# A change to a kernel

A Trainium2 kernel in raw Bass for eight cores. Each change is traced through the code before it is run; then its result is given, and at the end why.

## The inputs

From the reference program:

~~~python
kernel_name = 'mk_conv_preact_d2_conv_nhwc256_b5a441'
_drawn_inputs = setup_inputs
def setup_inputs(seed: int = 0):
    np.random.seed(seed)
    _w = jnp.asarray
    def _rec_inputs():
        import jax
        import jax.numpy as jnp
        _gk = jax.random.key(seed)
        x = -8.268e-05 + 0.9999 * jax.random.normal(jax.random.fold_in(_gk, 1), (16, 112, 112, 256), jnp.float32)
        return x
    x = _rec_inputs()
    def _L0_conv_setup():
        import jax, jax.numpy as jnp
        import numpy as np
        @jax.custom_vjp
        def ste_sign(x):
            return jnp.where(x >= 0, jnp.ones((), x.dtype), -jnp.ones((), x.dtype))
        def _ste_fwd(x):
            return (ste_sign(x), x)
        def _ste_bwd(x, g):
            return (g * (jnp.abs(x) <= 1).astype(g.dtype),)
        ste_sign.defvjp(_ste_fwd, _ste_bwd)
        key = jax.random.key(seed)
        k1, k2 = jax.random.split(key)
        x = jax.random.normal(k1, (16, 112, 112, 256), dtype=jnp.float32)
        kernel = jax.random.normal(k2, (3, 3, 256, 1), dtype=jnp.float32) * 0.1
        return {'x': x, 'kernel': kernel}
    _L0_conv_all = _L0_conv_setup()
    _L0_conv_in = {k: v for k, v in _L0_conv_all.items() if k in ('kernel', )}
    del _L0_conv_all
    def _L1_conv_setup():
        import jax, jax.numpy as jnp
        import numpy as np
        @jax.custom_vjp
        def ste_sign(x):
            return jnp.where(x >= 0, jnp.ones((), x.dtype), -jnp.ones((), x.dtype))
        def _ste_fwd(x):
            return (ste_sign(x), x)
        def _ste_bwd(x, g):
            return (g * (jnp.abs(x) <= 1).astype(g.dtype),)
        ste_sign.defvjp(_ste_fwd, _ste_bwd)
        key = jax.random.key(seed)
        k1, k2 = jax.random.split(key)
        x = jax.random.normal(k1, (16, 112, 112, 256), dtype=jnp.float32)
        kernel = jax.random.normal(k2, (3, 3, 256, 1), dtype=jnp.float32) * 0.1
        return {'x': x, 'kernel': kernel}
    _L1_conv_all = _L1_conv_setup()
    _L1_conv_in = {k: v for k, v in _L1_conv_all.items() if k in ('kernel', )}
    del _L1_conv_all
    return {
        "x": x,
        "L0_conv_kernel": _L0_conv_in["kernel"],
        "L1_conv_kernel": _L1_conv_in["kernel"],
    }
def setup_inputs(seed=0):
    import zlib
    import numpy as np
    out = dict(_drawn_inputs(seed))
    spreads = {}
    factors = {}
    for name, (base, spread) in spreads.items():
        noise = np.random.default_rng([zlib.crc32(name.encode()), seed]).standard_normal(out[name].shape)
        drawn = base * np.exp(spread * noise) if base else spread * noise
        out[name] = jnp.asarray(drawn.astype(out[name].dtype))
    for name, factor in factors.items():
        out[name] = (out[name] * factor).astype(out[name].dtype)
    return out
~~~

## The kernel

This version passes the check below.

~~~python
from contextlib import ExitStack
import numpy as np
import concourse.bass as bass
from concourse import mybir
from concourse.bass_utils import run_bass_kernel_spmd
ALU = mybir.AluOpType
ACT = mybir.ActivationFunctionType
AXES = mybir.AxisListType
F32 = mybir.dt.float32
BF16 = mybir.dt.bfloat16
FP8 = mybir.dt.float8e4
U32 = mybir.dt.uint32
BYTE = mybir.dt.uint8
NCORES = 8
N, H, W, C = 16, 112, 112, 256
GROUP = 8
CC = C // NCORES
GROUPS = CC // GROUP
ITEMS = GROUPS * N
LAYERS = 2
TAPS = 3
M = 128
PITCH = H + 1
BAND_ROW = TAPS * PITCH
LAYER_BANDS = GROUP * BAND_ROW
GROUP_BANDS = LAYERS * LAYER_BANDS
FIRST_BANDS = LAYER_BANDS + M - PITCH
REGION = GROUP_BANDS + M - PITCH + 1
ROW_W = M + REGION
BAND_RING = 2
COPIES = 28
PAIR = 2
PAIRS = ITEMS // PAIR
GROUP_PAIRS = N // PAIR
BUFFERS = 15
FETCHED = 8
SLOTS = 2
SLOT_PITCH = 256
MEAN1_AT = PAIR * W
MEANS0_AT = MEAN1_AT + PAIR
HALVES = 2
HALF = GROUP // HALVES
BANK_CHANNELS = 512 // SLOT_PITCH
MEANS_CHANNEL = GROUP - BANK_CHANNELS
PARTS = tuple(range(c, c + BANK_CHANNELS) for c in range(0, GROUP, BANK_CHANNELS))
PLACE_AHEAD, STORE_ROWS_AHEAD = 5, 4
FIRST_LOAD_BANDS_PAIR = 2
WARM_UP = (26, 6, 5)
LAST_WARM_UP = 4
WARM_W = 512
RING = 2
SUMS = 8
CONSTANTS = 11
FIRST_ONES = 5
DVE_SUMMED = (1, 3, 5)
EDGE_SUMS, NEXT_SUMS = 3, 4
FIRST_FILLS = 4
AVERAGERS = 2
GAPS = 3
DMA = 16
STEEP = 2.0 ** 120
def twice(half_word):
    return float(np.array([half_word << 16 | half_word], np.uint32).view(np.float32)[0])
def sign_conv_kernel(nc, x, k, out):
    band_rows = nc.dram_tensor("band_rows", [COPIES, GROUPS, ROW_W], BYTE, kind="Internal").ap()
    with ExitStack() as ctx:
        def sb(name, shape, dt):
            return ctx.enter_context(nc.sbuf_tensor(name, shape, dt))
        def sem(name):
            return ctx.enter_context(nc.semaphore(name))
        pairs = sb("pairs", [H, BUFFERS, GROUP, PAIR, W], F32)
        bands = sb("bands", [H + 1, BAND_RING, REGION], FP8)
        signs = [sb(f"signs{layer}", [H + 1, RING, GROUP, PAIR, W + 2], BF16) for layer in range(LAYERS)]
        unread = [sb(f"unread{layer}", [H, RING, GROUP, W], BF16) for layer in range(LAYERS)]
        pair_sums = sb("pair_sums", [H, SUMS, 2 * PAIR], F32)
        means = sb("means", [H, SLOTS, PAIR], F32)
        conv_sums = sb("conv_sums", [H, SUMS, PAIR], F32)
        compared = sb("compared", [H, GROUP, W], BF16)
        steep = sb("steep", [H, GROUP, W], BF16)
        averager = sb("averager", [H, H], F32)
        minus_averager = sb("minus_averager", [H, H], F32)
        idle = sb("idle", [H, WARM_W], BF16)
        probe = sb("probe", [H, 1], BF16)
        row_taps = sb("row_taps", [COPIES, GROUPS, GROUP, LAYERS, TAPS, TAPS], F32)
        rows = sb("rows", [COPIES, ROW_W], FP8)
        first_tap_sums = sb("first_tap_sums", [1, 3, GROUP, LAYERS, TAPS], F32)
        first_sums = sb("first_sums", [1, LAYERS, GROUP, TAPS, PITCH], FP8)
        last_half_sums = sb("last_half_sums", [H, PAIR], F32)
        taps = sb("taps", [LAYERS * CC, TAPS, TAPS], F32)
        tap_sums = sb("tap_sums", [LAYERS * CC, 3, TAPS], F32)
        sum_rows = sb("sum_rows", [LAYERS * CC, BAND_ROW + 1], FP8)
        slots = ctx.enter_context(nc.psum_tensor("slots", [M, SLOTS, GROUP, SLOT_PITCH], F32))
        idle_set = sem("idle_set")
        rows_cleared = sem("rows_cleared")
        constants_set = sem("constants_set")
        first_tap_sums_ready = sem("first_tap_sums_ready")
        first_sums_set = sem("first_sums_set")
        first_sums0_filled = sem("first_sums0_filled")
        row_taps_loaded = sem("row_taps_loaded")
        row_taps_signed = sem("row_taps_signed")
        taps_placed = sem("taps_placed")
        taps_loaded = sem("taps_loaded")
        taps_signed = sem("taps_signed")
        tap_sums_ready = sem("tap_sums_ready")
        sum_rows_ready = sem("sum_rows_ready")
        rows_stored = sem("rows_stored")
        layer1_loaded = sem("layer1_loaded")
        bands_loaded = [sem(f"bands_loaded{g}") for g in range(GROUPS)]
        loaded = [sem(f"loaded{b}") for b in range(BUFFERS)]
        stored = [sem(f"stored{b}") for b in range(BUFFERS)]
        image_sum_ready = sem("image_sum_ready")
        dve_sum_ready = sem("dve_sum_ready")
        conv_sum_ready = sem("conv_sum_ready")
        own_mean0_ready = sem("own_mean0_ready")
        last_half_total_ready = sem("last_half_total_ready")
        totals_ready = sem("totals_ready")
        means_ready = sem("means_ready")
        means_taken = sem("means_taken")
        compared_ready = sem("compared_ready")
        steep_ready = sem("steep_ready")
        first_sign0_ready = sem("first_sign0_ready")
        sign0_ready = sem("sign0_ready")
        conv0_ready = sem("conv0_ready")
        last_half_ready = sem("last_half_ready")
        sign1_ready = sem("sign1_ready")
        conv1_ready = sem("conv1_ready")
        added = sem("added")
        def pair(p):
            return pairs[:, p % BUFFERS, :, :, :]
        def item(i):
            return pairs[:, i // PAIR % BUFFERS, :, i % PAIR, :]
        def channels_of(half):
            return slice(half * HALF, (half + 1) * HALF)
        def slot_of(i):
            j = i % PAIR
            return slots[0:H, i // PAIR % SLOTS, :, j * W:(j + 1) * W]
        def means1_and_carried(p):
            return slots[0:H, p % SLOTS, MEANS_CHANNEL, MEAN1_AT:MEANS0_AT + PAIR]
        def means1(p):
            return slots[0:H, p % SLOTS, MEANS_CHANNEL, MEAN1_AT:MEANS0_AT]
        def carried(p):
            return slots[0:H, p % SLOTS, MEANS_CHANNEL, MEANS0_AT:MEANS0_AT + PAIR]
        def minus_mean1(i):
            at = MEAN1_AT + i % PAIR
            return slots[0:H, i // PAIR % SLOTS, MEANS_CHANNEL, at:at + 1]
        def own_mean0(i):
            return slots[0:H, i // PAIR, i % PAIR * BANK_CHANNELS, MEANS0_AT:MEANS0_AT + 1]
        def minus_mean0(i):
            at = i % PAIR
            return means[:, i // PAIR % SLOTS, at:at + 1]
        def image_sums(p):
            return pair_sums[:, (p - SLOTS) % SUMS, PAIR:2 * PAIR]
        def image_sum(i):
            return image_sums(i // PAIR)[:, i % PAIR:i % PAIR + 1]
        def sign_of(layer, i, channels):
            return signs[layer][0:H, i // PAIR % RING, channels, i % PAIR, 1:W + 1]
        def act_summed(i):
            return sum(1 for before in range(i + 1) if before not in DVE_SUMMED)
        def pieces(p):
            return {PAIRS - 1: GROUP // BANK_CHANNELS, PAIRS - 2: HALVES}.get(p, 1)
        def place_pair(g):
            return GROUP_PAIRS * (g - 1) - PLACE_AHEAD
        def store_rows_pair(g):
            return GROUP_PAIRS * (g - 1) - STORE_ROWS_AHEAD
        def load_bands_pair(g):
            return GROUP_PAIRS * (g - 1) if g >= BAND_RING else FIRST_LOAD_BANDS_PAIR
        def place_taps(g):
            row = rows[:, M:M + GROUP_BANDS].rearrange("r (l c d t) -> r l c d t", l=LAYERS, d=TAPS, t=PITCH)
            for dy in range(TAPS):
                nc.vector.tensor_scalar(row[:, :, :, :, TAPS - 1 - dy],
                                        row_taps[:, g, :, :, dy, :].rearrange("r c l d -> r l c d"),
                                        -4.0, None, ALU.mult, saturate=False).then_inc(taps_placed, 1)
        def store_rows(queue, g):
            queue.wait_ge(taps_placed, TAPS * (g + 1))
            queue.dma_start(band_rows[:, g, :], rows[:, :].bitcast(BYTE)).then_inc(rows_stored, DMA)
        def load_bands(queue, g, first, end, signal, partitions=range(0, H, COPIES)):
            for h in partitions:
                src = bass.AP(band_rows.tensor, g * ROW_W + M + 1 - h + first,
                              [[GROUPS * ROW_W - 1, COPIES], [1, end - first]])
                queue.dma_start(bands[h:h + COPIES, g % BAND_RING, first:end].bitcast(BYTE), src).then_inc(signal, DMA)
        def load_first_sums(queue, first, end, signal):
            flat = first_sums[:, :, :, :, :].rearrange("p l c d t -> p (l c d t)")
            queue.dma_start(bands[H:H + 1, 0, first:end].bitcast(BYTE), flat[:, first:end].bitcast(BYTE)).then_inc(signal, DMA)
        def load_sums(queue, g):
            for layer in range(LAYERS):
                channel = layer * CC + g * GROUP
                where = bands[H:H + 1, g % BAND_RING, layer * LAYER_BANDS:(layer + 1) * LAYER_BANDS]
                queue.dma_start(where.bitcast(BYTE).rearrange("p (c t) -> p c t", c=GROUP),
                                sum_rows[channel:channel + GROUP, 0:BAND_ROW].bitcast(BYTE)
                                ).then_inc(bands_loaded[g], DMA)
        block = ctx.enter_context(nc.Block())
        @block.sync
        def _(sp):
            def load(p):
                if p >= BUFFERS:
                    sp.wait_ge(stored[p % BUFFERS], p // BUFFERS * DMA)
                sp.dma_start(pair(p), x[p]).then_inc(loaded[p % BUFFERS], DMA)
            def store(p, channels):
                sp.dma_start(out[p, :, channels, :, :], pair(p)[:, channels, :, :]).then_inc(stored[p % BUFFERS], DMA)
            sp.dma_start(row_taps[:, :, :, :, :, :].rearrange("r g c l a b -> r (g c l a b)"),
                         bass.AP(k.tensor, 0, [[0, COPIES], [1, CC * LAYERS * TAPS * TAPS]])
                         ).then_inc(row_taps_loaded, DMA)
            load(0)
            sp.wait_ge(constants_set, GAPS)
            sp.wait_ge(rows_stored, DMA)
            load_bands(sp, 0, 0, FIRST_BANDS, bands_loaded[0], range(0, H // 2, COPIES))
            sp.wait_ge(first_sums_set, NEXT_SUMS)
            sp.wait_ge(first_sums0_filled, 1)
            load_first_sums(sp, 0, FIRST_BANDS, bands_loaded[0])
            load(1)
            load(2)
            load_bands(sp, 0, FIRST_BANDS, REGION - 1, layer1_loaded)
            sp.wait_ge(first_sums_set, NEXT_SUMS + 1)
            load_first_sums(sp, FIRST_BANDS, GROUP_BANDS, layer1_loaded)
            for p in range(3, FETCHED):
                load(p)
            store_rows(sp, 1)
            for p in range(PAIRS):
                if p + FETCHED < PAIRS:
                    load(p + FETCHED)
                for piece in range(pieces(p)):
                    size = GROUP // pieces(p)
                    sp.wait_ge(added, len(PARTS) * p + len(PARTS) // pieces(p) * (piece + 1))
                    store(p, slice(piece * size, (piece + 1) * size))
                for g in range(1, GROUPS):
                    if g >= BAND_RING and p == store_rows_pair(g):
                        store_rows(sp, g)
                    if p == load_bands_pair(g):
                        sp.wait_ge(rows_stored, DMA * (g + 1))
                        if g >= BAND_RING:
                            sp.wait_ge(conv1_ready, len(PARTS) * GROUP_PAIRS * (g - 1))
                        load_bands(sp, g, 0, REGION - 1, bands_loaded[g])
                        load_sums(sp, g)
            for b in range(BUFFERS):
                sp.wait_ge(stored[b], sum(pieces(p) for p in range(PAIRS) if p % BUFFERS == b) * DMA)
        @block.gpsimd
        def _(pool):
            mean = 1.0 / (H * W * GROUP)
            fills = [(averager[:, :], mean), (minus_averager[:, :], -mean),
                     (bands[96:H + 1, :, GROUP_BANDS:].bitcast(F32), 0.0),
                     (signs[0][96:H + 1, 1, :, :, :].bitcast(F32), twice(0xBF80))]
            fills += [(signs[0][96:H + 1, 0, :, :, :].bitcast(F32), twice(0xBF80))]
            fills += [(signs[1][96:H + 1, r, :, :, :].bitcast(F32), twice(0x3F80)) for r in range(RING)]
            fills += [(signs[layer][0:H, :, :, :, edge:edge + 1], beside)
                      for layer, beside in enumerate((-0.5, 0.5)) for edge in (0, W + 1)]
            for count, (where, value) in enumerate(fills):
                if count == FIRST_FILLS:
                    pool.wait_ge(taps_placed, TAPS)
                    pool.wait_ge(first_sums_set, EDGE_SUMS)
                if count:
                    pool.wait_ge(constants_set, count)
                nc.gpsimd.memset(where, value).then_inc(constants_set, 1)
            def clip0(i):
                nc.gpsimd.tensor_scalar(sign_of(0, i, slice(0, GROUP)), (compared if i % PAIR else steep)[:, :, :],
                                        0.0, -1.0, ALU.min, ALU.max).then_inc(sign0_ready, 1)
            def total(p):
                pool.wait_ge(conv_sum_ready, PAIR * (p + 1))
                if p >= SUMS:
                    pool.wait_ge(means_ready, p - SUMS + 1)
                where, first = pair_sums[:, p % SUMS, 0:PAIR], conv_sums[:, p % SUMS, :]
                if p == PAIRS - 1:
                    nc.gpsimd.tensor_tensor(where, image_sums(p), last_half_sums[:, :], ALU.add
                                            ).then_inc(last_half_total_ready, 1)
                    pool.wait_ge(last_half_total_ready, 1)
                    pool.wait_ge(conv_sum_ready, PAIR * (p + 1) + PAIR)
                    nc.gpsimd.tensor_tensor(where, where, first, ALU.add).then_inc(totals_ready, 1)
                else:
                    nc.gpsimd.tensor_tensor(where, image_sums(p), first, ALU.add).then_inc(totals_ready, 1)
            total(0)
            for p in range(PAIRS - 1):
                if p + SLOTS < PAIRS:
                    even, odd = (p + SLOTS) * PAIR, (p + SLOTS) * PAIR + 1
                    pool.wait_ge(means_taken, p + 1)
                    if p:
                        pool.wait_ge(sign0_ready, PAIR * p)
                    nc.gpsimd.tensor_scalar(steep[:, :, :], item(even), minus_mean0(even), STEEP,
                                            ALU.add, ALU.mult).then_inc(steep_ready, 1)
                    pool.wait_ge(conv0_ready, p + 1)
                    pool.wait_ge(steep_ready, p + 1)
                    clip0(even)
                    pool.wait_ge(compared_ready, p + 1)
                    clip0(odd)
                total(p + 1)
        @block.scalar
        def _(act):
            def sum_image(i):
                p = i // PAIR
                if i % PAIR == 0:
                    act.wait_ge(loaded[p % BUFFERS], (p // BUFFERS + 1) * DMA)
                if p >= SUMS:
                    act.wait_ge(totals_ready, p - SUMS + 1)
                count = act_summed(i) - 1
                if count >= RING:
                    act.wait_ge(image_sum_ready, count - RING + 1)
                nc.scalar.activation(unread[0][:, count % RING, :, :], item(i), ACT.Copy, scale=-1.0,
                                     accum_out=image_sum(i)).then_inc(image_sum_ready, 1)
            def sum_conv(i):
                p = i // PAIR
                act.wait_ge(conv0_ready, p + 1)
                if p >= SUMS:
                    act.wait_ge(totals_ready, p - SUMS + 1)
                if i >= RING:
                    act.wait_ge(conv_sum_ready, i - RING + 1)
                nc.scalar.activation(unread[1][:, i % RING, :, :], slot_of(i), ACT.Copy,
                                     accum_out=conv_sums[:, p % SUMS, i % PAIR:i % PAIR + 1]).then_inc(conv_sum_ready, 1)
            def sum_last_conv():
                p = PAIRS - 1
                act.wait_ge(totals_ready, p - SUMS + 1)
                for half in range(HALVES):
                    if half:
                        act.wait_ge(conv0_ready, p + 1)
                    else:
                        act.wait_ge(last_half_ready, 1)
                    channels = channels_of(half)
                    for j in range(PAIR):
                        sums = conv_sums[:, p % SUMS, j:j + 1] if half else last_half_sums[:, j:j + 1]
                        act.wait_ge(conv_sum_ready, (p + half) * PAIR + j - RING + 1)
                        nc.scalar.activation(unread[1][:, j, channels, :], slot_of(p * PAIR + j)[:, channels, :], ACT.Copy,
                                             accum_out=sums).then_inc(conv_sum_ready, 1)
            def compare(i):
                p = i // PAIR - SLOTS
                act.wait_ge(means_taken, p + 1)
                if p:
                    act.wait_ge(sign0_ready, PAIR * p)
                nc.scalar.activation(compared[:, :, :], item(i), ACT.Sign, bias=minus_mean0(i)).then_inc(compared_ready, 1)
            for layer in range(LAYERS):
                act.dma_start(taps[layer * CC:(layer + 1) * CC, :, :], k[:, layer, :, :]).then_inc(taps_loaded, DMA)
            act.wait_ge(idle_set, 1)
            nc.scalar.activation(probe[:, :], idle[:, 0:1], ACT.Sign)
            store_rows(act, 0)
            act.wait_ge(first_tap_sums_ready, 3)
            nc.scalar.activation(first_sums[:, 0, :, :, 1:H - 1],
                                 first_tap_sums[:, 2, :, 0, :].unsqueeze(3).broadcast_to([1, GROUP, TAPS, H - 2]),
                                 ACT.Copy, scale=2.0, saturate=False).then_inc(first_sums0_filled, 1)
            act.wait_ge(constants_set, GAPS)
            act.wait_ge(rows_stored, DMA)
            load_bands(act, 0, 0, FIRST_BANDS, bands_loaded[0], range(H // 2, H, COPIES))
            for i in range(SLOTS * PAIR):
                if i not in DVE_SUMMED:
                    sum_image(i)
            def sum_images(first, end):
                for i in range(first, min(end, ITEMS)):
                    if i not in DVE_SUMMED:
                        sum_image(i)
            summed = SLOTS * PAIR
            for p in range(PAIRS):
                if p == PAIRS - 1:
                    sum_last_conv()
                else:
                    for j in range(PAIR):
                        sum_conv(p * PAIR + j)
                sum_images(summed, summed + PAIR)
                summed += PAIR
                if p + SLOTS < PAIRS:
                    compare((p + SLOTS) * PAIR + 1)
                if p == 1:
                    sum_images(summed, summed + PAIR)
                    summed += PAIR
        @block.vector
        def _(dve):
            nc.vector.memset(idle[:, :].bitcast(U32), 0).then_inc(idle_set, 1)
            nc.vector.memset(rows[:, :].bitcast(U32), 0).then_inc(rows_cleared, 1)
            dve.wait_ge(row_taps_loaded, DMA)
            nc.vector.tensor_scalar(row_taps[:, 0, :, :, :, :], row_taps[:, 0, :, :, :, :], 0.0, 0.5, ALU.is_ge, ALU.subtract
                                    ).then_inc(row_taps_signed, 1)
            dve.wait_ge(rows_cleared, 1)
            dve.wait_ge(row_taps_signed, 1)
            place_taps(0)
            own_taps = row_taps[0:1, 0, :, :, :, :]
            upper, lower, whole = (first_tap_sums[:, s, :, :, :] for s in range(3))
            nc.vector.tensor_tensor(upper, own_taps[:, :, :, 0, :], own_taps[:, :, :, 1, :], ALU.add
                                    ).then_inc(first_tap_sums_ready, 1)
            nc.vector.tensor_tensor(lower, own_taps[:, :, :, 1, :], own_taps[:, :, :, 2, :], ALU.add
                                    ).then_inc(first_tap_sums_ready, 1)
            dve.wait_ge(first_tap_sums_ready, 2)
            nc.vector.tensor_tensor(whole, upper, own_taps[:, :, :, 2, :], ALU.add).then_inc(first_tap_sums_ready, 1)
            by_channel = first_sums[:, :, :, :, :].rearrange("p l c d t -> p c l d t")
            nc.vector.tensor_scalar(by_channel[:, :, :, :, 0], lower, 2.0, None, ALU.mult,
                                    saturate=False).then_inc(first_sums_set, 1)
            for column in (H - 1, H):
                nc.vector.tensor_scalar(by_channel[:, :, :, :, column], upper, 2.0, None, ALU.mult,
                                        saturate=False).then_inc(first_sums_set, 1)
            dve.wait_ge(first_tap_sums_ready, 3)
            for first, end in ((0, 1), (1, GROUP)):
                nc.vector.tensor_scalar(first_sums[:, 1, first:end, :, 1:H - 1],
                                        whole[:, first:end, 1, :].unsqueeze(3).broadcast_to([1, end - first, TAPS, H - 2]),
                                        2.0, None, ALU.mult, saturate=False).then_inc(first_sums_set, 1)
            def sum_image(i):
                dve.wait_ge(loaded[i // PAIR], DMA)
                nc.vector.tensor_reduce(image_sum(i), item(i), AXES.XY, ALU.add, negate=True).then_inc(dve_sum_ready, 1)
            def sign0(i):
                dve.wait_ge(own_mean0_ready, i + 1)
                nc.vector.tensor_scalar(sign_of(0, i, slice(0, GROUP)), item(i), own_mean0(i), 1.0,
                                        ALU.is_ge, ALU.subtract).then_inc(first_sign0_ready, 1)
            sum_image(1)
            dve.wait_ge(constants_set, FIRST_ONES)
            sign0(0)
            sign0(1)
            dve.wait_ge(taps_loaded, LAYERS * DMA)
            nc.vector.tensor_scalar(taps[:, :, :], taps[:, :, :], 0.0, 0.5,
                                    ALU.is_ge, ALU.subtract).then_inc(taps_signed, 1)
            dve.wait_ge(taps_signed, 1)
            upper, lower, whole = (tap_sums[:, s, :] for s in range(3))
            nc.vector.tensor_tensor(upper, taps[:, 0, :], taps[:, 1, :], ALU.add).then_inc(tap_sums_ready, 1)
            nc.vector.tensor_tensor(lower, taps[:, 1, :], taps[:, 2, :], ALU.add).then_inc(tap_sums_ready, 1)
            dve.wait_ge(tap_sums_ready, 2)
            nc.vector.tensor_tensor(whole, upper, taps[:, 2, :], ALU.add).then_inc(tap_sums_ready, 1)
            dve.wait_ge(tap_sums_ready, 3)
            sums = sum_rows[:, 0:BAND_ROW].rearrange("c (d t) -> c d t", d=TAPS)
            nc.vector.tensor_scalar(sums, whole.unsqueeze(2).broadcast_to([LAYERS * CC, TAPS, PITCH]),
                                    2.0, None, ALU.mult, saturate=False).then_inc(sum_rows_ready, 1)
            dve.wait_ge(sum_rows_ready, 1)
            nc.vector.tensor_scalar(sums[:, :, 0], lower, 2.0, None, ALU.mult,
                                    saturate=False).then_inc(sum_rows_ready, 1)
            nc.vector.tensor_scalar(sums[:, :, H - 1], upper, 2.0, None, ALU.mult,
                                    saturate=False).then_inc(sum_rows_ready, 1)
            nc.vector.tensor_scalar(row_taps[:, 1:, :, :, :, :], row_taps[:, 1:, :, :, :, :], 0.0, 0.5, ALU.is_ge, ALU.subtract
                                    ).then_inc(row_taps_signed, 1)
            dve.wait_ge(row_taps_signed, 2)
            dve.wait_ge(rows_stored, DMA)
            place_taps(1)
            sum_image(3)
            sign0(2)
            sign0(3)
            sum_image(5)
            def take_means(p):
                dve.wait_ge(means_ready, p + 1)
                if p + SLOTS < PAIRS:
                    nc.vector.tensor_copy(means[:, p % SLOTS, :], carried(p)).then_inc(means_taken, 1)
            def bit1(p, half):
                if p >= RING:
                    dve.wait_ge(conv1_ready, len(PARTS) * (p - RING + 1))
                channels = channels_of(half)
                for i in range(p * PAIR, (p + 1) * PAIR):
                    nc.vector.scalar_tensor_tensor(sign_of(1, i, channels), slot_of(i)[:, channels, :], minus_mean1(i),
                                                   item(i)[:, channels, :], ALU.subtract, ALU.is_le).then_inc(sign1_ready, 1)
            def add(p, part):
                dve.wait_ge(conv1_ready, len(PARTS) * p + part + 1)
                channels = slice(PARTS[part].start, PARTS[part].stop)
                where = pair(p)[:, channels, :, :]
                taken = slots[0:H, p % SLOTS, channels, 0:PAIR * W].rearrange("h c (j w) -> h c j w", j=PAIR)
                nc.vector.tensor_tensor(where, where, taken, ALU.subtract).then_inc(added, 1)
            for p in range(PAIRS):
                take_means(p)
                for half in range(HALVES):
                    bit1(p, half)
                kept = len(PARTS) // HALVES
                if p == PAIRS - 1:
                    for part in range(len(PARTS) - kept, len(PARTS)):
                        add(p - 1, part)
                for part in range(len(PARTS) - kept if p == PAIRS - 2 else len(PARTS)):
                    add(p, part)
                for g in range(BAND_RING, GROUPS):
                    if p == place_pair(g):
                        dve.wait_ge(rows_stored, DMA * g)
                        place_taps(g)
        @block.tensor
        def _(pe):
            def warm_up(count):
                for _ in range(count):
                    nc.tensor.matmul(slots[:, SLOTS - 1, GROUP - BANK_CHANNELS:GROUP, :].rearrange("m c w -> m (c w)"),
                                     idle[:, 0:M], idle[:, :], start=True, stop=True, skip_group_check=True)
            def keep_warm(slot, count):
                for _ in range(count):
                    nc.tensor.matmul(slots[:, slot, 0:BANK_CHANNELS, 0:PAIR * W], idle[:, 0:M],
                                     idle[:, 0:BANK_CHANNELS * PAIR * W].rearrange("h (c w) -> h c w", c=BANK_CHANNELS),
                                     start=False, stop=True, skip_group_check=True)
            def bring_own_mean0(i):
                if i in DVE_SUMMED:
                    pe.wait_ge(dve_sum_ready, DVE_SUMMED.index(i) + 1)
                else:
                    pe.wait_ge(image_sum_ready, act_summed(i))
                nc.tensor.matmul(own_mean0(i), minus_averager[:, :], image_sum(i),
                                 start=True, stop=True, skip_group_check=True).then_inc(own_mean0_ready, 1)
            def bring_means(p):
                pe.wait_ge(totals_ready, p + 1)
                if p + SLOTS < PAIRS:
                    pe.wait_ge(image_sum_ready, act_summed((p + SLOTS + 1) * PAIR - 1))
                    if p == 0:
                        pe.wait_ge(dve_sum_ready, len(DVE_SUMMED))
                    where, what = means1_and_carried(p), pair_sums[:, p % SUMS, :]
                else:
                    where, what = means1(p), pair_sums[:, p % SUMS, 0:PAIR]
                nc.tensor.matmul(where, averager[:, :], what,
                                 start=False, stop=True, skip_group_check=True).then_inc(means_ready, 1)
            def conv(layer, p, part):
                g = p // GROUP_PAIRS
                channels = PARTS[part]
                if layer == 1:
                    if channels.start % HALF == 0:
                        pe.wait_ge(sign1_ready, (HALVES * p + channels.start // HALF + 1) * PAIR)
                elif p < SLOTS:
                    if part == 0:
                        pe.wait_ge(first_sign0_ready, (p + 1) * PAIR)
                else:
                    if part == 0:
                        pe.wait_ge(sign0_ready, (p - SLOTS + 1) * PAIR)
                    pe.wait_ge(added, len(PARTS) * (p - SLOTS) + part + 1)
                if p == 0 and part == 0:
                    pe.wait_ge(constants_set, CONSTANTS)
                    if layer == 1:
                        pe.wait_ge(layer1_loaded, (H // COPIES + 1) * DMA)
                if layer == 0 and p % GROUP_PAIRS == 0 and part == 0:
                    pe.wait_ge(bands_loaded[g], (H // COPIES + (LAYERS if g else 1)) * DMA)
                for c in channels:
                    for dx in range(TAPS):
                        at = ((layer * GROUP + c) * TAPS + dx) * PITCH
                        last = nc.tensor.matmul(
                            slots[:, p % SLOTS, c, 0:PAIR * W], bands[:, g % BAND_RING, at:at + M],
                            signs[layer][:, p % RING, c, :, dx:dx + W],
                            start=(layer == 0 and c % BANK_CHANNELS == 0 and dx == 0),
                            stop=(layer == 1 and dx == TAPS - 1), skip_group_check=True)
                        if layer == 0 and c == BANK_CHANNELS - 1 and dx == TAPS - 1 and p >= SLOTS:
                            bring_means(p - SLOTS + 1)
                if layer == 1:
                    last.then_inc(conv1_ready, 1)
                elif channels.stop == GROUP:
                    last.then_inc(conv0_ready, 1)
                elif p == PAIRS - 1 and channels.stop == HALF:
                    last.then_inc(last_half_ready, 1)
            pe.wait_ge(idle_set, 1)
            warm_up(WARM_UP[0])
            pe.wait_ge(constants_set, AVERAGERS)
            bring_own_mean0(0)
            bring_own_mean0(1)
            warm_up(WARM_UP[1])
            for part in range(len(PARTS)):
                conv(0, 0, part)
            bring_own_mean0(2)
            bring_own_mean0(3)
            warm_up(WARM_UP[2])
            for part in range(len(PARTS)):
                conv(0, 1, part)
                if part == len(PARTS) // HALVES - 1:
                    bring_means(0)
            for p in range(PAIRS):
                for part in range(len(PARTS)):
                    conv(1, p, part)
                if p + SLOTS >= PAIRS and p + 1 < PAIRS:
                    bring_means(p + 1)
                if p == PAIRS - 2:
                    pe.wait_ge(added, len(PARTS) * p + 1)
                    keep_warm(p % SLOTS, LAST_WARM_UP)
                if p + SLOTS < PAIRS:
                    for part in range(len(PARTS)):
                        conv(0, p + SLOTS, part)
def build_program():
    nc = bass.Bass("TRN2", target_bir_lowering=False)
    x = nc.dram_tensor("x", [PAIRS, H, GROUP, PAIR, W], F32, kind="ExternalInput").ap()
    k = nc.dram_tensor("k", [CC, LAYERS, TAPS, TAPS], F32, kind="ExternalInput").ap()
    out = nc.dram_tensor("out", [PAIRS, H, GROUP, PAIR, W], F32, kind="ExternalOutput").ap()
    sign_conv_kernel(nc, x, k, out)
    return nc
def kernel(x, L0_conv_kernel, L1_conv_kernel):
    x = np.asarray(x).reshape(N // PAIR, PAIR, H, W, NCORES, GROUPS, GROUP).transpose(4, 5, 0, 2, 6, 1, 3)
    x = np.ascontiguousarray(x).reshape(NCORES, PAIRS, H, GROUP, PAIR, W)
    k = np.stack([np.asarray(a).reshape(TAPS, TAPS, C).transpose(2, 0, 1)
                  for a in (L0_conv_kernel, L1_conv_kernel)], axis=1)
    in_maps = [{"x": x[c], "k": np.ascontiguousarray(k[c * CC:(c + 1) * CC])} for c in range(NCORES)]
    res = run_bass_kernel_spmd(build_program(), in_maps, core_ids=list(range(NCORES)))
    out = np.stack([res.results[c]["out"] for c in range(NCORES)])
    out = out.reshape(NCORES, GROUPS, N // PAIR, H, GROUP, PAIR, W).transpose(2, 5, 3, 6, 0, 1, 4)
    return np.ascontiguousarray(out).reshape(N, H, W, C)
~~~

## The check

Each version is built for the chip and then run in the instruction-level simulator with its race detector on. The run must end, and the outputs must be finite and agree with the reference within bounds. A version can fail by a data race, a semaphore race, a deadlock, NaN or inf, wrong values, a read of memory that it has not written, or a refusal by the build. The simulator fills memory that was never written with NaN and refuses most reads of bytes that still belong to an earlier tile.

## Change 1, to the kernel above

~~~diff
--- before.py
+++ after.py
@@ -45,14 +45,16 @@
 PARTS = tuple(range(c, c + BANK_CHANNELS) for c in range(0, GROUP, BANK_CHANNELS))
 PLACE_AHEAD, STORE_ROWS_AHEAD = 5, 4
 FIRST_LOAD_BANDS_PAIR = 2
-WARM_UP = (26, 6, 5)
+WARM_UP = (22, 8, 6)
 LAST_WARM_UP = 4
 WARM_W = 512
 RING = 2
 SUMS = 8
 CONSTANTS = 11
 FIRST_ONES = 5
-DVE_SUMMED = (1, 3, 5)
+DVE_SUMMED = (0, 1, 3, 5)
+FIRST_ROWS_W = M + 1 + FIRST_BANDS
+ROWS_PAIR = 5
 EDGE_SUMS, NEXT_SUMS = 3, 4
 FIRST_FILLS = 4
 AVERAGERS = 2
@@ -170,6 +172,12 @@
                 nc.vector.tensor_scalar(row[:, :, :, :, TAPS - 1 - dy],
                                         row_taps[:, g, :, :, dy, :].rearrange("r c l d -> r l c d"),
                                         -4.0, None, ALU.mult, saturate=False).then_inc(taps_placed, 1)
+        def rows_done(g):
+            return (g + 2) * DMA
+        def store_first_rows(queue):
+            queue.wait_ge(taps_placed, TAPS)
+            for first, end in ((0, FIRST_ROWS_W), (FIRST_ROWS_W, ROW_W)):
+                queue.dma_start(band_rows[:, 0, first:end], rows[:, first:end].bitcast(BYTE)).then_inc(rows_stored, DMA)
         def store_rows(queue, g):
             queue.wait_ge(taps_placed, TAPS * (g + 1))
             queue.dma_start(band_rows[:, g, :], rows[:, :].bitcast(BYTE)).then_inc(rows_stored, DMA)
@@ -201,20 +209,10 @@
                          bass.AP(k.tensor, 0, [[0, COPIES], [1, CC * LAYERS * TAPS * TAPS]])
                          ).then_inc(row_taps_loaded, DMA)
             load(0)
-            sp.wait_ge(constants_set, GAPS)
-            sp.wait_ge(rows_stored, DMA)
-            load_bands(sp, 0, 0, FIRST_BANDS, bands_loaded[0], range(0, H // 2, COPIES))
-            sp.wait_ge(first_sums_set, NEXT_SUMS)
-            sp.wait_ge(first_sums0_filled, 1)
-            load_first_sums(sp, 0, FIRST_BANDS, bands_loaded[0])
-            load(1)
-            load(2)
-            load_bands(sp, 0, FIRST_BANDS, REGION - 1, layer1_loaded)
-            sp.wait_ge(first_sums_set, NEXT_SUMS + 1)
-            load_first_sums(sp, FIRST_BANDS, GROUP_BANDS, layer1_loaded)
-            for p in range(3, FETCHED):
+            for p in range(1, FETCHED):
                 load(p)
-            store_rows(sp, 1)
+                if p == ROWS_PAIR:
+                    store_rows(sp, 1)
             for p in range(PAIRS):
                 if p + FETCHED < PAIRS:
                     load(p + FETCHED)
@@ -226,7 +224,7 @@
                     if g >= BAND_RING and p == store_rows_pair(g):
                         store_rows(sp, g)
                     if p == load_bands_pair(g):
-                        sp.wait_ge(rows_stored, DMA * (g + 1))
+                        sp.wait_ge(rows_stored, rows_done(g))
                         if g >= BAND_RING:
                             sp.wait_ge(conv1_ready, len(PARTS) * GROUP_PAIRS * (g - 1))
                         load_bands(sp, g, 0, REGION - 1, bands_loaded[g])
@@ -327,14 +325,21 @@
                 act.dma_start(taps[layer * CC:(layer + 1) * CC, :, :], k[:, layer, :, :]).then_inc(taps_loaded, DMA)
             act.wait_ge(idle_set, 1)
             nc.scalar.activation(probe[:, :], idle[:, 0:1], ACT.Sign)
-            store_rows(act, 0)
+            store_first_rows(act)
             act.wait_ge(first_tap_sums_ready, 3)
             nc.scalar.activation(first_sums[:, 0, :, :, 1:H - 1],
                                  first_tap_sums[:, 2, :, 0, :].unsqueeze(3).broadcast_to([1, GROUP, TAPS, H - 2]),
                                  ACT.Copy, scale=2.0, saturate=False).then_inc(first_sums0_filled, 1)
             act.wait_ge(constants_set, GAPS)
+            act.wait_ge(first_sums_set, NEXT_SUMS)
+            act.wait_ge(first_sums0_filled, 1)
+            load_first_sums(act, 0, FIRST_BANDS, bands_loaded[0])
             act.wait_ge(rows_stored, DMA)
-            load_bands(act, 0, 0, FIRST_BANDS, bands_loaded[0], range(H // 2, H, COPIES))
+            load_bands(act, 0, 0, FIRST_BANDS, bands_loaded[0])
+            act.wait_ge(rows_stored, rows_done(0))
+            load_bands(act, 0, FIRST_BANDS, REGION - 1, layer1_loaded)
+            act.wait_ge(first_sums_set, NEXT_SUMS + 1)
+            load_first_sums(act, FIRST_BANDS, GROUP_BANDS, layer1_loaded)
             for i in range(SLOTS * PAIR):
                 if i not in DVE_SUMMED:
                     sum_image(i)
@@ -392,6 +397,7 @@
                 dve.wait_ge(own_mean0_ready, i + 1)
                 nc.vector.tensor_scalar(sign_of(0, i, slice(0, GROUP)), item(i), own_mean0(i), 1.0,
                                         ALU.is_ge, ALU.subtract).then_inc(first_sign0_ready, 1)
+            sum_image(0)
             sum_image(1)
             dve.wait_ge(constants_set, FIRST_ONES)
             sign0(0)
@@ -417,7 +423,7 @@
             nc.vector.tensor_scalar(row_taps[:, 1:, :, :, :, :], row_taps[:, 1:, :, :, :, :], 0.0, 0.5, ALU.is_ge, ALU.subtract
                                     ).then_inc(row_taps_signed, 1)
             dve.wait_ge(row_taps_signed, 2)
-            dve.wait_ge(rows_stored, DMA)
+            dve.wait_ge(rows_stored, rows_done(0))
             place_taps(1)
             sum_image(3)
             sign0(2)
@@ -452,7 +458,7 @@
                     add(p, part)
                 for g in range(BAND_RING, GROUPS):
                     if p == place_pair(g):
-                        dve.wait_ge(rows_stored, DMA * g)
+                        dve.wait_ge(rows_stored, rows_done(g - 1))
                         place_taps(g)
         @block.tensor
         def _(pe):
~~~

### Trace

1. The diff, in order.
   - Constants: `WARM_UP` becomes (22, 8, 6), `DVE_SUMMED` becomes (0, 1, 3, 5), and `FIRST_ROWS_W` and `ROWS_PAIR` are added.
   - `rows_done(g)` gives `(g + 2) * DMA`. `store_first_rows` stores group 0's rows in two column pieces, both incrementing `rows_stored`.
   - SP loses all group 0 band loads. It loads pairs 1 to 7 and stores group 1's rows after pair 5. Its later wait on `rows_stored` becomes `rows_done(g)`.
   - ACT calls `store_first_rows`, then loads the first sums, the bands and the layer 1 part.
   - DVE gains `sum_image(0)`, and its waits before `place_taps` become `rows_done`.

2. Widths of the pieces.
   - LAYER_BANDS = 8·3·113 = 2712, so FIRST_BANDS = 2712+128−113 = 2727. GROUP_BANDS = 5424, REGION = 5440, ROW_W = 5568.
   - FIRST_ROWS_W = 128+1+2727 = 2856, so the pieces are columns 0..2855 and 2856..5567.
   - `load_bands` for partition q = h+r starts at column 129−q+first. The first part ends, for q = 0, at 129+2727 = 2856 exclusive, exactly inside piece one.
   - The layer 1 part starts, for q = 111, at 129−111+2727 = 2745 and ends at 129+5439 = 5568. It needs both pieces and is in bounds.

3. Totals of `rows_stored`.
   - Group 0 adds 32 and each later group 16. `rows_done(0)` = 32, `rows_done(1)` = 48, `rows_done(2)` = 64, `rows_done(3)` = 80.
   - DVE waits for 32 before `place_taps(1)`, 48 before group 2 and 64 before group 3. SP waits for 48, 64 and 80 before its loads.
   - Each of these equals the full sum of everything issued so far, because the next store waits for taps placed after that total. These waits close.

4. A wait for less is ACT's `act.wait_ge(rows_stored, DMA)`. Does 16 mean that piece one has landed?
   - `store_first_rows` issues both DMAs back to back, with no wait between them, and each carries `.then_inc(rows_stored, DMA)`. Between them and this wait stand `first_tap_sums_ready`, an activation, `constants_set`, `first_sums_set`, `first_sums0_filled` and the DMA of the first sums. None of them waits for a row store.
   - So two DMAs are in flight on one semaphore, with a joint total of 32, and the wait asks for 16. The Trainium skill's page "DMA: Bandwidth & Descriptors" states that completion is not FIFO per issuing engine, and that with two DMAs sharing a semaphore the later one's early engine completions can fill the count before the earlier one has landed.
   - With 28 rows outermost on both sides, that page's rule for k gives 14. The sequencer posts 2 at once for each DMA, so 4 are present at issue. Twelve more engine completions from a mix of the pieces reach 16.
   - For example, 6 completions of piece one and 6 of piece two open the wait while eight engines of piece one have not landed.
   - The next instructions, `load_bands(act, 0, 0, FIRST_BANDS, bands_loaded[0])`, read `band_rows[:, 0, 18:2856]`, which is piece one. No other line orders that read with the store. The same queue is no substitute by the same page.

5. Did the code before the change have this exposure? There group 0 was one DMA of 16, and group 1's store followed DVE's wait for 16 and `place_taps(1)`, so at the wait for 16 only one DMA could contribute. The ambiguity arises from the split.

6. Group 0's band loads moved to ACT: counts and gap.
   - `bands_loaded[0]` gets one sums DMA and four band DMAs, 80 = (4+1)·16, which PE waits for. `layer1_loaded` gets the same 80.
   - ACT waits `constants_set >= 3`, so the pool memset of the gap columns is complete before the layer 1 part overwrites them.
   - `load_first_sums(act, 0, 2727, ...)` reads 2712 elements of layer 0 and 15 of layer 1, channel 0. Waits for 4 on `first_sums_set` and 1 on `first_sums0_filled` cover the edge columns, channel 0 and the ACT fill. The second call waits for 5. These close.

7. `DVE_SUMMED` with item 0.
   - DVE now sums 0, 1, 3, 5 in that order, and PE waits at 1, 2 and 3 for items 0, 1 and 3. Item 2 waits for `act_summed(2)` = 1 on `image_sum_ready`, and ACT's first sum is item 2.
   - `bring_means(0)` waits for `act_summed(5)` = 2 (items 2 and 4) and for 4 DVE sums. `sum_image(0)` waits for `loaded[0]`, and writes `pair_sums[:, 6, 2:3]`, which PE reads after the increment. A middle item, 16, is ACT's: it waits for `totals_ready` 1, which follows PE's reads for pair 0.

8. Is there a cycle?
   - SP at pair 5 waits for `taps_placed` = 6. DVE reaches `place_taps(1)` after `sign0(0)` and `sign0(1)`, which need PE's averages of pair 0, and after 32 on `rows_stored` from ACT.
   - ACT's stores need only `taps_placed` = 3. Its later waits need first sums that DVE issues before any image sum, and pool fills 0 to 2, which need nothing of DVE.
   - Loads 0 to 5 precede SP's wait, so items 0 to 11 are supplied. Pairs 6 and 7 come later without feeding DVE's startup. No cycle forms.

9. The warm-up counts only repeat matmuls from `idle`, set before PE starts, into slot 1 channels 6 and 7. `own_mean0(2)` and `own_mean0(3)` lie in channels 0 and 2, other banks. Layer 0 convolution later starts each bank afresh.

10. Weighing. Widths, totals, sums and startup order close. Step 4 stays open: a wait for 16 out of 32 that increments of two unordered DMAs can meet. It is a property of the issued instructions on every run, while actual stale bytes behind it depend on timing. The expected first failure is a report of a semaphore race on `rows_stored`, with a data race on `band_rows` as its consequence.

Verdict before the run: it fails with a semaphore race (chance of passing: 10 in 100).

### Result

The version failed with a semaphore race.

~~~text
SemaphoreRace: Activation (I-582) waits for semaphore $113 rows_stored >= 16, which can be met by Activation (I-574) (incremented it to 16) and also by Activation (I-575) (incremented it to 32): on hardware the wait may pass after either.
~~~

## Trying a fix

Step 4 of the trace found it: ACT's wait for `rows_stored >= 16` can be met by I-574 or I-575, the two DMAs of `store_first_rows`, which split the total of 32. Piece one needs its own semaphore; waiting for 32 would undo the split. DVE then waits for both before `place_taps(1)`.

~~~diff
--- before.py
+++ after.py
@@ -106,4 +106,5 @@
         tap_sums_ready = sem("tap_sums_ready")
         sum_rows_ready = sem("sum_rows_ready")
+        first_rows_stored = sem("first_rows_stored")
         rows_stored = sem("rows_stored")
         layer1_loaded = sem("layer1_loaded")
@@ -174,9 +175,9 @@
                                         -4.0, None, ALU.mult, saturate=False).then_inc(taps_placed, 1)
         def rows_done(g):
-            return (g + 2) * DMA
+            return (g + 1) * DMA
         def store_first_rows(queue):
             queue.wait_ge(taps_placed, TAPS)
-            for first, end in ((0, FIRST_ROWS_W), (FIRST_ROWS_W, ROW_W)):
-                queue.dma_start(band_rows[:, 0, first:end], rows[:, first:end].bitcast(BYTE)).then_inc(rows_stored, DMA)
+            for first, end, signal in ((0, FIRST_ROWS_W, first_rows_stored), (FIRST_ROWS_W, ROW_W, rows_stored)):
+                queue.dma_start(band_rows[:, 0, first:end], rows[:, first:end].bitcast(BYTE)).then_inc(signal, DMA)
         def store_rows(queue, g):
             queue.wait_ge(taps_placed, TAPS * (g + 1))
@@ -335,5 +336,5 @@
             act.wait_ge(first_sums0_filled, 1)
             load_first_sums(act, 0, FIRST_BANDS, bands_loaded[0])
-            act.wait_ge(rows_stored, DMA)
+            act.wait_ge(first_rows_stored, DMA)
             load_bands(act, 0, 0, FIRST_BANDS, bands_loaded[0])
             act.wait_ge(rows_stored, rows_done(0))
@@ -424,4 +425,5 @@
                                     ).then_inc(row_taps_signed, 1)
             dve.wait_ge(row_taps_signed, 2)
+            dve.wait_ge(first_rows_stored, DMA)
             dve.wait_ge(rows_stored, rows_done(0))
             place_taps(1)
~~~

Piece one is now the only source of `first_rows_stored`, so 16 means it has landed. `rows_stored` totals 16, 32, 48 and 64 for the four groups, matching the new `rows_done`, and each later store follows DVE's wait for the total before it. DVE waits for both pieces before overwriting `rows`. The new risks are the extra semaphore and a fault elsewhere in the moved loads, hidden so far; the recount finds none. Chance of passing: 90 in 100.

The patched version passed the check.

The run confirms that the patched version passes with `first_rows_stored` added; it was not run on a chip. The patch cures the fault and keeps the split: ACT can still load the first bands while the second piece is in flight. It costs one semaphore and gives up no overlap. DVE's added wait keeps the order that the old total of 32 gave; no run tested that hunk alone. The printed code shows no other place to mend.

## Why change 1 failed

The rule that decides the case comes from the message and from the Trainium skill's page "DMA: Bandwidth & Descriptors": completion is not FIFO per issuing engine, and two DMAs in flight on one semaphore can fill each other's count. Before the change one DMA stored group 0, and DVE's wait for its full count stood before the next store. On a chip, `load_bands` could read `band_rows` before the first piece has landed, so harm is possible; not run.

The trace in hindsight. The forecast was right. Step 4 decided it, with the right wait, the two stores and the k of 14 for 28 rows.

Step 10's data race is a consequence that no message shows.

To carry over. When two DMAs increment one semaphore, as after a split, check every wait for less than the joint total: unless the second's issuer knows the first DMA complete when it issues the second, as behind a wait for the first DMA's full count, the smaller count does not identify the first DMA.
